# A change to a kernel

A Trainium2 kernel in raw Bass. Each change is traced through the code before it is run; then its result is given, and at the end why.

## The inputs

From the reference program:

~~~python
kernel_name = 'mk_xattn_ffn_d2_seqx_r4_1ce000'
~~~

The reference program's inputs, by name, type and shape:

~~~text
x: float32 [16, 128, 256]
ctx_1024: float32 [16, 128, 256]
L0_xattn_igate_kernel: float32 [768, 4]
L0_xattn_igate_bias: float32 [4]
L0_xattn_fgate_kernel: float32 [768, 4]
L0_xattn_fgate_bias: float32 [4]
L0_xattn_outnorm_scale: float32 [256]
L0_ffn_w_gate: float32 [768, 256]
L0_ffn_w_up: float32 [768, 256]
L0_ffn_w_down: float32 [256, 768]
L1_xattn_w_q: float32 [256, 256]
L1_xattn_b_q: float32 [256]
L1_xattn_w_k: float32 [256, 256]
L1_xattn_b_k: float32 [256]
L1_xattn_w_v: float32 [256, 256]
L1_xattn_b_v: float32 [256]
L1_xattn_w_o: float32 [256, 256]
L1_xattn_b_o: float32 [256]
L1_ffn_w_router: float32 [256, 8]
L1_ffn_wi: float32 [8, 256, 1024]
L1_ffn_wo: float32 [8, 1024, 256]
~~~

## The kernel

This version passes the check below. Parts that the changes do not touch are left out, as marked.

~~~python
from contextlib import ExitStack
import numpy as np
import concourse.bass as bass
from concourse import mybir
F32 = mybir.dt.float32
BF16 = mybir.dt.bfloat16
I32 = mybir.dt.int32
U32 = mybir.dt.uint32
I16 = mybir.dt.int16
U16 = mybir.dt.uint16
ALU = mybir.AluOpType
ACT = mybir.ActivationFunctionType
# ... lines 13 to 42 left out
def at(t, b):
    if isinstance(b, int):
# ... lines 45 to 49 left out
def free_after(eng, sem, b, per=1):
    if isinstance(b, int) and b < 2:
        return
    eng.wait_ge(sem, (b - 1) * per)
def build(nc, A, out, STOP=99):
    x_d = A["x"].rearrange("b s d -> s b d")
    ctx_d = A["ctx_1024"].rearrange("b s d -> s b d")
    NB, S, D = A["x"].shape
# ... lines 58 to 74 left out
    with ctx:
# ... lines 76 to 103 left out
        X = sb("X", [P, NB, D])
# ... lines 105 to 112 left out
        arena = sb("arena", [P, 2 * FT * NB * S])
# ... lines 114 to 121 left out
        HALF = FT * NB * S
# ... lines 123 to 132 left out
        CX = view(HALF, NB, D)
# ... lines 134 to 150 left out
        QT = view(9216, 2, KD, P)
        AO = view(9728, 2, D)
        AT = view(10240, 2, KD, P)
        HT = view(0, 2, NFT, ROWS)
        XE = view(5120, 2, 3, RW)
        XET = view(6704, 2, KD, ROWS)
        YG = view(7984, 3, D)
        SEL = view(8752, 2 * NB * SELW // 2).bitcast(BF16).rearrange("p (u b c) -> p u b c", u=2, b=NB)
        XR = view(12160, NB, RW)
        WI = view(16384, 2, KD, NF)
        WO = view(20480, 2, NFT, D)
        wgate_f = view(12088, 6 * 2 * NH0 + P)
        wgate_g = wgate_f[:, 0:6 * 2 * NH0].rearrange("p (k g) -> p k g", k=6)
        ST = sb("ST", [P, NB * NH0, 6])
        mean = sb("mean", [P, NB * NH0])
        rstd = sb("rstd", [P, NB * NH0])
        s1 = sb("s1", [P, NB * NH0])
        s2 = sb("s2", [P, NB * NH0])
        s3 = sb("s3", [P, NB * NH0])
        var = sb("var", [P, NB * NH0])
        lnv = sb("lnv", [P, NB * NH0])
        yv = sb("yv", [P, NB * NH0])
        GA = view(HALF + 4096 + 4608 + 2048, NB, 2 * NH0)
        AG = sb("AG", [P, NB, 2 * NH0])
        MAu = sb("MAu", [P, 2, 2 * NH0])
        lf = view(11120, NB, NH0)
        az = view(11184, NB, NH0)
        ez = view(11248, NB, NH0)
        Acol = view(11312, NB, NH0)
        aT = view(10736, P)[0:NB * NH0]
        mT = view(10864, P)[0:NB * NH0]
        zT = view(10992, P)[0:NB * NH0]
        nm = sb("nm", [P, NB, NH0])
        nmx = view(11376, NB, NH0)
        den = sb("den", [P, 2, NB * NH0])
        am = sb("am", [P, 2, 24])
        gm = sb("gm", [P, 2])
        gr = sb("gr", [2, 2])
        gd = sb("gd", [2, 2])
        sc = sb("sc", [P, 24])
        wam, wsc, winv = (view(10304 + 144 * n, 3, 48) for n in range(3))
        rm = sb("rm", [P, 2, NH1])
        rs = sb("rs", [P, 2, NH1])
        LG = XR[:, :, D:]
        r1 = sb("r1", [P, NB])
        gates = sb("gates", [P, TOPK, NB])
        gcol = sb("gcol", [P, 2, 3])
        num = sb("num", [P, 2, 3])
        token = sb("token", [P, NE, 3], U32)
        RT = [XIT[:, 256 * n:256 * n + 256] for n in range(5)]
        OH, pos, tmp = (RT[n].rearrange("p (k b e) -> p k b e", k=TOPK, b=NB) for n in (0, 1, 2))
        tot, inc = (RT[n].rearrange("p (g e k t) -> p g e k t", g=NG, e=NE, k=TOPK) for n in (3, 4))
        q1 = XIT[:, 1280:1408].rearrange("p (b e) -> p b e", b=NB)
        rank8 = XIT[:, 1408:1536].rearrange("p (b e) -> p b e", b=NB)
        place = XIT[:, 1536:1664].rearrange("p (b e) -> p b e", b=NB)
        shift = XIT[:, 1664:1792].rearrange("p (b e) -> p b e", b=NB)
        segm = XIT[:, 1792:2048]
        OHb = XIT[:, 2048:2176].bitcast(BF16)
        placeb = XIT[:, 2176:2240].bitcast(BF16).rearrange("p (b e) -> p b e", b=NB)
        LW = XIT[:, 2240:2368].rearrange("p (b e) -> p b e", b=NB)
        cidx_f = XIT[:, 2368:2368 + SELW]
        ids_f = XIT[:, 2560:2560 + 2 * NB].rearrange("p (b c) -> p b c", b=NB)
        pA = ctx.enter_context(nc.psum_tensor("pA", [P, 4, 512], F32))
        pB = ctx.enter_context(nc.psum_tensor("pB", [P, 2, 512], F32))
        pC = ctx.enter_context(nc.psum_tensor("pC", [P, 2, 512], F32))
        ps = [pA[:, i, :] for i in range(4)] + [pB[:, i, :] for i in range(2)] + [pC[:, i, :] for i in range(2)]
        S_ = {}
        class Sems:
            def __getitem__(self, name):
                if name not in S_:
                    S_[name] = sem(name)
                return S_[name]
        s = Sems()
        block = ctx.enter_context(nc.Block())
        def chain(eng, name):
            count = [0]
            def link(ins):
                count[0] += 1
                ins.then_inc(s[name], 1)
                eng.wait_ge(s[name], count[0])
# ... lines 231 to 237 stand in the diff
            return t[:, :, :].rearrange("p m k -> p (m k)")[:, cols(b, WB)]
        def H_b(b):
            return H[:, cols(b, NH0), :].rearrange("p h d -> p (h d)")
        def F_b(t, b):
            return t[:, :, cols(b, P)]
        @block.sync
        def _(sp):
            def bcast(dst, src):
                sp.dma_start(dst, src.partition_broadcast(P)).then_inc(s["small_in"], 16)
            def late(dst, src):
                sp.dma_start(dst, src.partition_broadcast(P)).then_inc(s["late_in"], 16)
            def quarter(dst, src, q, name):
                sp.dma_start(dst[:, 4 * q:4 * q + 4, :], src[:, 4 * q:4 * q + 4, :]).then_inc(s[name], 16)
            for q in range(XQ):
                quarter(X, x_d, q, f"x_in{q}")
            gk = wgate_g
            sp.dma_start(gk[:, :, 0:NH0], A["L0_xattn_igate_kernel"].rearrange("(k p) h -> p k h", p=P)).then_inc(s["small_in"], 16)
            sp.dma_start(gk[:, :, NH0:], A["L0_xattn_fgate_kernel"].rearrange("(k p) h -> p k h", p=P)).then_inc(s["small_in"], 16)
            bcast(gb[:, 0:NH0], A["L0_xattn_igate_bias"])
            bcast(gb[:, NH0:], A["L0_xattn_fgate_bias"])
            quarter(CX, ctx_d, 0, "c_in")
            quarter(CX, ctx_d, 1, "c_in")
            quarter(CX, ctx_d, 2, "c_in")
            quarter(CX, ctx_d, 3, "c_in")
            sp.dma_start(WN[:, 0, :].rearrange("p (t d) -> p t d", t=FT), A["L0_ffn_w_up"].rearrange("(t p) d -> p t d", p=P)).then_inc(s["wbig_in"], 16)
            sp.dma_start(WN[:, 1, :].rearrange("p (t d) -> p t d", t=FT), A["L0_ffn_w_gate"].rearrange("(t p) d -> p t d", p=P)).then_inc(s["wbig_in"], 16)
            sp.dma_start(WN[:, 2, :].rearrange("p (t d) -> p t d", t=KD), A["L0_ffn_w_down"].rearrange("(t p) d -> p t d", p=P)).then_inc(s["wbig_in"], 16)
            late(oscale[:, :], A["L0_xattn_outnorm_scale"])
            late(bv[:, :], A["L1_xattn_b_v"])
            late(bo[:, :], A["L1_xattn_b_o"])
            sp.dma_start(bk[:, :], A["L1_xattn_b_k"].rearrange("(k p) -> p k", p=P), allow_slow_non_contiguous=True).then_inc(s["late_in"], 16)
            sp.dma_start(bq[:, :], A["L1_xattn_b_q"].rearrange("(k p) -> p k", p=P), allow_slow_non_contiguous=True).then_inc(s["late_in"], 16)
            sp.dma_start(wrt[:, :, :], A["L1_ffn_w_router"].rearrange("(k p) e -> p k e", p=P)).then_inc(s["late_in"], 16)
            for n, nme in ((1, "k"), (2, "v"), (0, "q"), (3, "o")):
                sp.dma_start(LN[:, n], A[f"L1_xattn_w_{nme}"].rearrange("(k p) d -> p k d", p=P)).then_inc(s[f"w{nme}_in"], 16)
            if STOP <= 1:
                sp.wait_ge(s["dump"], 1)
                sp.dma_start(out.rearrange("b s d -> s b d"), X[:, :, :]).then_inc(s["out_done"], 16)
                sp.wait_ge(s["out_done"], 16)
                return
            def ctx_again(b, u, h):
                if isinstance(b, int) and b < 2:
                    sp.wait_ge(s["tr2_done"], NB)
                free_after(sp, s["tr4_done"], b)
                sp.dma_start(Cu[:, u, :], at(ctx_d, b)).then_inc(s[f"ctx_in{u}"], 16)
            steps(sp, NB, [(ctx_again, 0)])
            if STOP <= 3:
                sp.wait_ge(s["dump"], 1)
                sp.dma_start(out.rearrange("b s d -> s b d"), X[:, :, :]).then_inc(s["out_done"], 16)
                sp.wait_ge(s["out_done"], 16)
                return
            def weights_in(e, u, h):
                if isinstance(e, int) and e < 2:
                    sp.wait_ge(s["gm_ready"], 4)
                free_after(sp, s["h_done"], e, NFT)
                sp.dma_start(WI[:, u], A["L1_ffn_wi"][bass.ds(e, 1)].squeeze(0).rearrange("(k p) f -> p k f", p=P)).then_inc(s[f"wi_in{u}"], 16)
            def weights_out(e, u, h):
                free_after(sp, s["ec_done"], e, 3)
                sp.dma_start(WO[:, u], A["L1_ffn_wo"][bass.ds(e, 1)].squeeze(0).rearrange("(k p) f -> p k f", p=P)).then_inc(s[f"wo_in{u}"], 16)
            weights_in(0, 0, 0)
            weights_out(0, 0, 0)
            weights_in(1, 1, 0)
            weights_out(1, 1, 0)
            for q in range(XQ):
                sp.wait_ge(s["x3_ready"], 4 * q + 4)
                sp.dma_start(out.rearrange("b s d -> s b d")[:, 4 * q:4 * q + 4, :], X[:, 4 * q:4 * q + 4, :]).then_inc(s["x3_out"], 16)
            xr = xr_d.rearrange("(b p) d -> p b d", p=P)
            for q in range(XQ):
                sp.wait_ge(s["xr_ready"], 2 * q + 2)
                sp.dma_start(xr[:, 4 * q:4 * q + 4, 0:D], XR[:, 4 * q:4 * q + 4, 0:D]).then_inc(s["xr_out"], 16)
            sp.wait_ge(s["probs"], 1)
            sp.dma_start(xr[:, :, D:], LG[:, :, :]).then_inc(s["xr_out"], 16)
            def both(e, u, h):
                if isinstance(e, int) and e < 2:
                    return
                weights_in(e, u, h)
                weights_out(e, u, h)
            steps(sp, NE, [(both, 0)])
            sp.wait_ge(s["rows_out"], 16 * 3 * NE)
            sp.wait_ge(s["x3_out"], 16 * XQ)
        @block.gpsimd
        def _(pool):
            link = chain(pool, "pool_chain")
            nc.gpsimd.memset(ones[:, :], 1.0)
            nc.gpsimd.memset(onesb[:, :], 1.0)
            nc.gpsimd.memset(ids[:, :], 0.0)
            nc.gpsimd.memset(zT[:, :], 0.0)
            nc.gpsimd.memset(V[:, :, :, DH1:], 1.0)
            nc.gpsimd.memset(Vf[:, NB * VW:], 0.0)
            nc.gpsimd.memset(wgate_f[:, 6 * 2 * NH0:], 0.0)
            nc.gpsimd.memset(wrt_f[:, KD * NE:], 0.0)
            nc.gpsimd.memset(VU[:, :, :, DH0:], 1.0)
            nc.gpsimd.memset(VUf[:, :, VUW:], 0.0)
            link(nc.gpsimd.memset(ident[:, :], 0.0))
            nc.gpsimd.affine_select(out=ident[:, :], in_=ident[:, :], compare_op=ALU.not_equal, fill=1.0,
                                    base=0, pattern=[[-1, P]], channel_multiplier=1)
            nc.gpsimd.affine_select(out=tri[:, :], in_=ones[:, :], compare_op=ALU.is_ge, fill=0.0,
                                    base=0, pattern=[[1, P]], channel_multiplier=-1)
            nc.gpsimd.affine_select(out=stri[:, :], in_=onesb[:, :], compare_op=ALU.is_gt, fill=0.0,
                                    base=0, pattern=[[1, P]], channel_multiplier=-1)
            nc.gpsimd.iota(pidx[:, 0:1], pattern=[[0, 1]], base=0, channel_multiplier=1).then_inc(s["consts"], 1)
            def w_scale(b, u, h):
                pool.wait_ge(s["w_step"], 5 * b + 5)
                nc.gpsimd.tensor_tensor(W_b(b), W_b(b), S_b(wsc, b).unsqueeze(2).broadcast_to([P, WB, BLK]), ALU.mult).then_inc(s["w_q"], 1)
            steps(pool, W1, [(w_scale, 0)])
            def causal(b, u, h):
                pool.wait_ge(s["c_ready"], b + 1)
                nc.gpsimd.tensor_tensor(HC[:, u], HC[:, u], tri[:, :].unsqueeze(1).broadcast_to([P, NH0, P]), ALU.mult).then_inc(s["c_masked"], 1)
            def copy_v(b, u, h):
                free_after(pool, s["av_done"], b)
                c = at(CX, b).rearrange("p (h d) -> p h d", h=NH0)
                nc.gpsimd.tensor_tensor(VU[:, u, :, 0:DH0], c, ones[:, 0:DH0].unsqueeze(1).broadcast_to([P, NH0, DH0]), ALU.mult).then_inc(s["v_copied"], 1)
            pool.wait_ge(s["c_in"], 16 * XQ)
            steps(pool, NB, [(copy_v, 0), (causal, 0)])
            for b in range(W1, NB):
                w_scale(b, b % 2, b // 2)
            pool.wait_ge(s["late_in"], 16 * 6)
            def h_scale(b, u, h):
                pool.wait_ge(s["h_normed"], b + 1)
                pool.wait_ge(s["last_normed"], b + 1)
                nc.gpsimd.tensor_tensor(H_b(b), H_b(b), oscale[:, :], ALU.mult).then_inc(s["h_scaled"], 1)
            steps(pool, NB, [(h_scale, 0)])
            if STOP <= 1:
                return
            def v_bias(b, u, h):
                pool.wait_ge(s["kv_copied"], b + 1)
                v = at(V, b)[:, :, 0:DH1]
                nc.gpsimd.tensor_tensor(v, v, bv[:, :].rearrange("p (h d) -> p h d", h=NH1), ALU.add).then_inc(s["v_biased"], 1)
            steps(pool, NB, [(v_bias, 0)])
            if STOP <= 2:
                return
            def split_keys(b, u, h):
                if isinstance(b, int) and b == 0:
                    pool.wait_ge(s["down_done"], NB)
                free_after(pool, s["scores"], b)
                for r in range(2):
                    last = nc.gpsimd.tensor_tensor(KM[:, u, :, r, :], KT[:, :, cols(b, P)], par[:, r:r + 1].unsqueeze(2).broadcast_to([P, KD, P]), ALU.mult)
                last.then_inc(s["km_ready"], 1)
            def add_bo(b, u, h):
                pool.wait_ge(s["xn3"], b + 1)
                nc.gpsimd.tensor_tensor(at(X, b), at(X, b), bo[:, :], ALU.add).then_inc(s["bo_added"], 1)
            steps(pool, NB, [(split_keys, 0), (add_bo, 0)])
            if STOP <= 3:
                return
            nc.gpsimd.iota(rank8[:, :, :], pattern=[[0, NB], [-1, NE]], base=NE, channel_multiplier=0,
                           allow_small_or_imprecise_dtypes=True)
            nc.gpsimd.iota(cidx_f, pattern=[[1, SELW]], base=1, channel_multiplier=0, allow_small_or_imprecise_dtypes=True)
            nc.gpsimd.iota(ids_f[:, :, 0], pattern=[[P, NB]], base=-NB * P, channel_multiplier=0, allow_small_or_imprecise_dtypes=True)
            nc.gpsimd.iota(ids_f[:, :, 1], pattern=[[0, NB]], base=0, channel_multiplier=1, allow_small_or_imprecise_dtypes=True)
            pool.wait_ge(s["o_done"], NB)
            nc.gpsimd.memset(XE[:, :, :, :], 0.0)
            nc.gpsimd.memset(YG[:, :, :], 0.0)
            link(nc.gpsimd.iota(segm[:, :], pattern=[[0, NG * NE], [1, TOPK * TG]], base=0,
                                channel_multiplier=0, allow_small_or_imprecise_dtypes=True))
            nc.gpsimd.tensor_scalar(segm[:, :], segm[:, :], 1.0, None, ALU.min).then_inc(s["tables"], 1)
            def indirect(e, c, dram, sbuf, gather):
                n = P if c < 2 else ROWS - 2 * P
                where = bass.IndirectOffsetOnAxis(ap=token[0:n, e, c:c + 1], axis=0)
                if gather:
                    return nc.gpsimd.indirect_dma_start(out=sbuf[0:n, c, :], out_offset=None, in_=dram, in_offset=where,
                                                        bounds_check=NB * S - 1, oob_is_err=False)
                return nc.gpsimd.indirect_dma_start(out=dram, out_offset=where, in_=sbuf[0:n, c, :], in_offset=None,
                                                    bounds_check=NB * S - 1, oob_is_err=False)
            pool.wait_ge(s["xr_out"], 16 * (XQ + 1))
            pool.wait_ge(s["x3_out"], 16 * XQ)
            for t in range(NE + 3):
                if t < NE:
                    pool.wait_ge(s["token_ready"], t + 1)
                    if t >= 2:
                        pool.wait_ge(s["xe_tr"], t - 1)
                        pool.wait_ge(s["gcol_ready"], t - 1)
                    for c in range(3):
                        indirect(t, c, xr_d, XE[:, t % 2], True).then_inc(s[f"xe_in{t % 2}"], 16)
                e = t - 3
                if e >= 0:
                    if e >= 1:
                        pool.wait_ge(s["rows_out"], 16 * 3 * e)
                    for c in range(3):
                        indirect(e, c, out_rows, YG, True).then_inc(s["yg_in"], 16)
                    for c in range(3):
                        pool.wait_ge(s["y_ready"], 3 * e + c + 1)
                        indirect(e, c, out_rows, YG, False).then_inc(s["rows_out"], 16)
        @block.scalar
        def _(act):
            link = chain(act, "act_chain")
            def rsqrt(k, n):
                act.wait_ge(s["ln_var"], k + 1)
                link(nc.scalar.activation(lnv[:, 0:n], var[:, 0:n], ACT.Ln))
                nc.scalar.activation(yv[:, 0:n], lnv[:, 0:n], ACT.Exp, scale=-0.5).then_inc(s["ln_y"], 1)
            rsqrt(0, NB)
            def copy_t(b, u, h):
                act.wait_ge(s["tr_done"], b + 1)
                free_after(act, s["g_done"], b)
                nc.scalar.activation(XCT[:, u], ps[u][:, :].rearrange("p (k n) -> p k n", k=4), ACT.Copy).then_inc(s["xct_ready"], 1)
            steps(act, NB, [(copy_t, 0)])
            act.wait_ge(s["fgate_dve"], 1)
# ... lines 434 to 472 left out
            def gate_chunk(c):
                for f in range(FT):
                    evacuate(G, "gate", c, f)
                    if f < 4 and not (isinstance(c, int) and c == 3):
# ... lines 477 to 487 left out
            def up_chunk(c):
                for f in range(FT):
# ... lines 490 to 493 left out
                    early = isinstance(c, int) and c == 0 and f < 2
# ... lines 495 to 503 left out
                    if u == 1 and not (isinstance(c, int) and c == 3 and f == 3):
# ... lines 505 to 539 left out
                for e in range(2):
                    act.wait_ge(s["s_sub"], 2 * b + e + 1)
                    part = PR[:, u, e * NH1 // 2:(e + 1) * NH1 // 2, :]
                    nc.scalar.activation(part, part, ACT.Exp).then_inc(s["p_ready"], 1)
            def pt_copy(b, u, groups):
                for g in groups:
                    act.wait_ge(s["pt_tr"], b * 4 + g + 1)
                    nc.scalar.activation(PT[:, u, 4 * g:4 * g + 4, :], pC[:, g % 2, :].rearrange("p (k n) -> p k n", k=4), ACT.Copy).then_inc(s["pt_ready"], 1)
            def pt_first(b, u, h):
                free_after(act, s["pv_done"], b)
                pt_copy(b, u, (0, 1))
            def pt_third(b, u, h):
                pt_copy(b, u, (2,))
            def pt_last(b, u, h):
                pt_copy(b, u, (3,))
            def at_copy(b, u, h):
                act.wait_ge(s["a_tr"], b + 1)
                free_after(act, s["o_done"], b)
                nc.scalar.activation(AT[:, u], ps[4][:, 0:2 * P].rearrange("p (k n) -> p k n", k=2), ACT.Copy).then_inc(s["at_ready"], 1)
            steps(act, NB, [(exps, 2), (xt_copy, 0), (pt_first, 2), (q_out, 0), (pt_third, 2), (at_copy, 3), (pt_last, 2)])
            rsqrt(4, NB)
            if STOP <= 3:
                return
            def xt4(c, u, h):
                act.wait_ge(s["d_tr"], c + 1)
                free_after(act, s["d_lg"], c)
                nc.scalar.activation(XCT[:, u], ps[u][:, :].rearrange("p (k n) -> p k n", k=4), ACT.Copy).then_inc(s["d_xt"], 1)
            steps(act, NB // 2, [(xt4, 0)])
            act.wait_ge(s["lg_sub"], 1)
            nc.scalar.activation(LG[:, :, :], LG[:, :, :], ACT.Exp).then_inc(s["lg_exp"], 1)
            def xet(e, u, h):
                act.wait_ge(s["xe_tr"], e + 1)
                free_after(act, s["h_done"], e, NFT)
                for k in range(KD):
                    last = nc.scalar.activation(XET[:, u, k, :], ps[k][:, 0:ROWS], ACT.Copy)
                last.then_inc(s["xet_ready"], 1)
            def relu(e, u, h):
                free_after(act, s["ec_done"], e, 3)
                for f in range(NFT):
                    act.wait_ge(s["h_done"], e * NFT + f + 1)
                    nc.scalar.activation(HT[:, u, f, :], ps[2 + f % 2][:, 0:ROWS], ACT.Relu).then_inc(s["h_relu"], 1)
            steps(act, NE, [(relu, 1), (xet, 0)])
        @block.vector
        def _(dve):
            link = chain(dve, "dve_chain")
            V_ = nc.vector
            def moments(k, n, N, factor=None):
                st = ST[:, 0:n, :]
                m0, m1, v0, v1 = (st[:, :, c] for c in (1, 4, 2, 5))
                V_.tensor_tensor(s1[:, 0:n], m0, m1, ALU.add)
                V_.tensor_tensor(s3[:, 0:n], v0, v1, ALU.add)
                link(V_.tensor_tensor(s2[:, 0:n], m0, m1, ALU.subtract))
                V_.tensor_scalar(mean[:, 0:n], s1[:, 0:n], 0.5, None, ALU.mult)
                V_.tensor_scalar(s3[:, 0:n], s3[:, 0:n], 1.0 / N, EPS if factor is None else 0.0, ALU.mult, ALU.add)
                link(V_.scalar_tensor_tensor(out=lnv[:, 0:n], in0=s2[:, 0:n], scalar=0.25, in1=s2[:, 0:n], op0=ALU.mult, op1=ALU.mult))
                if factor is None:
                    V_.tensor_tensor(var[:, 0:n], s3[:, 0:n], lnv[:, 0:n], ALU.add).then_inc(s["ln_var"], 1)
                else:
                    link(V_.tensor_tensor(s1[:, 0:n], s3[:, 0:n], lnv[:, 0:n], ALU.add))
                    link(V_.tensor_tensor(s1[:, 0:n], s1[:, 0:n], factor, ALU.mult))
                    link(V_.tensor_tensor(s1[:, 0:n], s1[:, 0:n], factor, ALU.mult))
                    V_.tensor_scalar(var[:, 0:n], s1[:, 0:n], EPS, None, ALU.add).then_inc(s["ln_var"], 1)
                dve.wait_ge(s["ln_y"], k + 1)
                link(V_.tensor_tensor(s1[:, 0:n], yv[:, 0:n], yv[:, 0:n], ALU.mult))
                link(V_.tensor_tensor(s1[:, 0:n], s1[:, 0:n], var[:, 0:n], ALU.mult))
                link(V_.tensor_scalar(s1[:, 0:n], s1[:, 0:n], -0.5, 1.5, ALU.mult, ALU.add))
                link(V_.tensor_tensor(rstd[:, 0:n], s1[:, 0:n], yv[:, 0:n], ALU.mult))
                if factor is not None:
                    link(V_.tensor_tensor(rstd[:, 0:n], rstd[:, 0:n], factor, ALU.mult))
            def normed(dst, b):
                return V_.tensor_scalar(dst, at(X, b), mean[:, cols(b, 1)], rstd[:, cols(b, 1)], ALU.subtract, ALU.mult)
            dve.wait_ge(s["consts"], 1)
            link(V_.tensor_scalar(pidx[:, 1:2], pidx[:, 0:1], 16, None, ALU.bitwise_and))
            V_.tensor_scalar(par[:, 0:1], pidx[:, 1:2], 0.0, None, ALU.is_equal)
            link(V_.tensor_scalar(par[:, 1:2], pidx[:, 1:2], 0.0, None, ALU.is_gt))
            for q in range(XQ):
                dve.wait_ge(s[f"x_in{q}"], 16)
                for b in range(4 * q, 4 * q + 4):
                    last = V_.bn_stats(ST[:, b, :], X[:, b, :])
            link(last)
            moments(0, NB, D)
            dve.wait_ge(s["small_in"], 16 * 4)
            V_.tensor_tensor(wgate_g[:, 2:4, :], wgate_g[:, 2:4, :], wgate_g[:, 4:6, :], ALU.add).then_inc(s["gw_ready"], 1)
            dve.wait_ge(s["c_in"], 16 * XQ)
            def copy_ctx(b, u, h):
                free_after(dve, s["tr_done"], b)
                V_.tensor_copy(Cu[:, u, :], at(CX, b))
            def norm1(b, u, h):
                normed(T[:, u, :], b).then_inc(s["xln_ready"], 1)
            def w_max(b, u, h):
                if isinstance(b, int) and b == 0:
                    dve.wait_ge(s["wbig_in"], 16 * 3)
                V_.tensor_reduce(S_b(wam, b), W_b(b), AX.X, ALU.max, apply_absolute_value=True).then_inc(s["w_step"], 1)
            def w_scale(b, u, h):
                dve.wait_ge(s["w_step"], 5 * b + 1)
                V_.tensor_scalar(S_b(wsc, b), S_b(wam, b), 1.0 / 7.0, TINY, ALU.mult, ALU.max).then_inc(s["w_step"], 1)
            def w_round(b, u, h):
                w, in_ = W_b(b), S_b(winv, b)
                dve.wait_ge(s["w_step"], 5 * b + 2)
                V_.reciprocal(in_, S_b(wsc, b)).then_inc(s["w_step"], 1)
                dve.wait_ge(s["w_step"], 5 * b + 3)
                V_.tensor_tensor(w, w, in_.unsqueeze(2).broadcast_to([P, WB, BLK]), ALU.mult).then_inc(s["w_step"], 1)
                dve.wait_ge(s["w_step"], 5 * b + 4)
                V_.tensor_scalar(w, w, ROUND, -ROUND, ALU.add, ALU.add).then_inc(s["w_step"], 1)
            def first_part(fn):
                return lambda b, u, h: None if isinstance(b, int) and b >= W1 else fn(b, u, h)
            steps(dve, NB, [(first_part(w_max), 4), (copy_ctx, 0), (first_part(w_scale), 4), (norm1, 0), (first_part(w_round), 4)])
            dve.wait_ge(s["g_done"], NB)
            V_.tensor_tensor(GA[:, :, :], ps[6][:, 0:NB * 2 * NH0].rearrange("p (b g) -> p b g", b=NB), gb[:, :].unsqueeze(1).broadcast_to([P, NB, 2 * NH0]),
                             ALU.add).then_inc(s["ga_ready"], 1)
            dve.wait_ge(s["ga_ready"], 1)
            fg, ig = GA[:, :, NH0:], GA[:, :, 0:NH0]
            V_.scalar_tensor_tensor(out=az[:, :, :], in0=fg, scalar=-1.0, in1=fg, op0=ALU.mult, op1=ALU.max).then_inc(s["fgate_dve"], 1)
            link(V_.tensor_scalar(lf[:, :, :], fg, 0.0, None, ALU.min))
            dve.wait_ge(s["fgate_act"], 1)
            V_.tensor_tensor(lf[:, :, :], lf[:, :, :], ez[:, :, :], ALU.subtract).then_inc(s["fgate_dve"], 1)
            dve.wait_ge(s["fgate_pe"], 1)
            cs = ps[7][:, 256:256 + NB * NH0].rearrange("p (b h) -> p b h", h=NH0)
            V_.tensor_tensor(AG[:, :, NH0:], ig, cs, ALU.subtract)
            V_.tensor_tensor(Acol[:, :, :], ig, cs, ALU.subtract).then_inc(s["fgate_dve"], 1)
            dve.wait_ge(s["fgate_pe"], 2)
            link(V_.tensor_copy(aT[:, :], ps[7][0:NB * NH0, 0:P]))
            V_.tensor_tensor_scan(mT[:, :], zT[:, :], aT[:, :], -3e38, ALU.add, ALU.max).then_inc(s["fgate_dve"], 1)
            dve.wait_ge(s["fgate_pe"], 3)
            mcol = ps[7][:, P:P + NB * NH0].rearrange("p (b h) -> p b h", h=NH0)
            link(V_.tensor_copy(AG[:, :, 0:NH0], mcol))
            V_.tensor_tensor(nmx[:, :, :], cs, AG[:, :, 0:NH0], ALU.add).then_inc(s["fgate_dve"], 1)
            def norm2(b, u, h):
                free_after(dve, s["tr2_done"], b)
                free_after(dve, s["decay"], b)
                free_after(dve, s["mb_done"], b)
                V_.tensor_copy(MAu[:, u, :], at(AG, b))
                V_.tensor_copy(Cu[:, u, :], at(CX, b))
                normed(T[:, u, :], b).then_inc(s["xln2_ready"], 1)
            def copy_c(b, u, h):
                dve.wait_ge(s["tr2_done"], b + 1)
                free_after(dve, s["qk_done"], b)
                if isinstance(b, int) and b < 2:
                    dve.wait_ge(s["g_done"], NB)
                V_.tensor_scalar(XCT[:, u, 0:2], ps[u][:, 0:2 * P].rearrange("p (k n) -> p k n", k=2), 0.125, None, ALU.mult)
                V_.tensor_copy(XCT[:, u, 2:4], ps[u][:, 2 * P:4 * P].rearrange("p (k n) -> p k n", k=2)).then_inc(s["c_copied"], 1)
            def weigh(b, u, h):
                dve.wait_ge(s["qk_done"], b + 1)
                dve.wait_ge(s["decay"], b + 1)
                free_after(dve, s["av_done"], b)
                V_.scalar_tensor_tensor(out=HC[:, u].rearrange("p (r k) n -> p r (k n)", r=2), in0=HD[:, u].rearrange("p (r k) n -> p r (k n)", r=2),
                                        scalar=1.0, in1=pB[:, :, 0:2 * P], op0=ALU.min, op1=ALU.mult).then_inc(s["c_ready"], 1)
            def head_stats(b, u, h):
                dve.wait_ge(s["u_copied"], b + 1)
                for n in range(NH0):
                    last = V_.bn_stats(ST[:, cols(b * NH0 + n, 1), :].squeeze(1), at(HU, b)[:, n, 0:DH0])
                last.then_inc(s["hst"], 1)
            def weights_rest(b, u, h):
                if isinstance(b, int) and b < NB - W1:
                    w_max(W1 + b, u, h)
                    w_scale(W1 + b, u, h)
                    w_round(W1 + b, u, h)
            steps(dve, NB, [(weights_rest, 1), (copy_c, 1), (norm2, 0), (weigh, 2), (head_stats, 4)])
            dve.wait_ge(s["hst"], NB)
            dve.wait_ge(s["fgate_act"], 2)
            dve.wait_ge(s["u_copied"], NB)
            d = [den[:, n, :].rearrange("p (b h) -> p b h", h=NH0) for n in range(2)]
            rowsum = HU[:, :, :, DH0]
            link(V_.scalar_tensor_tensor(out=d[0], in0=rowsum, scalar=-1.0, in1=rowsum, op0=ALU.mult, op1=ALU.max))
            link(V_.tensor_tensor(d[1], d[0], nm[:, :, :], ALU.max))
            link(V_.tensor_scalar(d[0], d[1], 1e-6, None, ALU.add))
            link(V_.reciprocal(d[1], d[0]))
            moments(1, NB * NH0, DH0, den[:, 1, :])
# ... lines 708 to 747 left out
            def gate_chunk(c):
                for f in range(FT):
                    if f < 4 and not (isinstance(c, int) and c == 3):
# ... lines 751 to 775 left out
            def up_chunk(c):
                for j in range(4):
# ... lines 778 to 780 left out
                    if not (isinstance(c, int) and c == 0 and j < 1):
# ... lines 782 to 957 left out
        def _(pe):
# ... lines 959 to 996 left out
            def scores0(b, u, h):
                pe.wait_ge(s["c_copied"], b + 1)
                if not (isinstance(b, int) and b < 1):
# ... lines 1000 to 1004 left out
            def values0(b, u, h):
# ... lines 1006 to 1008 left out
                if isinstance(b, int) and b == 0:
# ... lines 1010 to 1055 left out
            def gate_chunk(c):
                pe.wait_ge(s["xit_ready"], 4 * c + 4)
                for f in range(FT):
                    if not (isinstance(c, int) and c == 0):
                        pe.wait_ge(s["gate_out"], (c - 1) * FT + f + 1)
                    product(wgtT, "gate", c, f)
                    if f < 4 and not (isinstance(c, int) and c == 3):
# ... lines 1063 to 1069 left out
            def up_chunk(c):
                for f in range(FT):
                    if isinstance(c, int):
# ... lines 1073 to 1081 left out
            def turn4(b, u, h):
                pe.wait_ge(s[f"ctx_in{u}"], (h + 1) * 16)
                if isinstance(b, int) and b == 0:
# ... lines 1085 to 1110 left out
            def c_turn(b, u, h):
                pe.wait_ge(s["xn3"], b + 1)
                if isinstance(b, int) and b < 4:
# ... lines 1114 to 1131 left out
            def scores_first(b, u, h):
                pe.wait_ge(s["qt_ready"], b + 1)
                pe.wait_ge(s["km_ready"], b + 1)
                if not (isinstance(b, int) and b < 1):
# ... lines 1136 to 1139 left out
            def turn_group(b, u, g):
                if not (isinstance(b, int) and 4 * b + g < 2):
# ... lines 1142 to 1156 left out
            def values_first(b, u, h):
                if not (isinstance(b, int) and b < 1):
# ... lines 1159 to 1168 left out
            def a_turn(b, u, h):
                pe.wait_ge(s["ao_ready"], b + 1)
                if isinstance(b, int) and b + 3 >= NB:
# ... lines 1172 to 1203 left out
            def e_tokens(e, u, h):
                pe.wait_ge(s["sel_ready"], e + 1)
                if not (isinstance(e, int) and e < 1):
# ... lines 1207 to 1213 left out
            def e_turn(e, u, h):
                pe.wait_ge(s[f"xe_in{u}"], (h + 1) * 48)
                if not (isinstance(e, int) and e < 1):
# ... lines 1217 to 1222 left out
            def e_hidden(e, u, h):
                pe.wait_ge(s["xet_ready"], e + 1)
                pe.wait_ge(s[f"wi_in{u}"], (h + 1) * 16)
                for f in range(NFT):
                    if not (isinstance(e, int) and e * NFT + f < 2):
# ... lines 1228 to 1231 left out
            def e_out(e, u, h):
                pe.wait_ge(s["h_relu"], (e + 1) * NFT)
                pe.wait_ge(s[f"wo_in{u}"], (h + 1) * 16)
                if not (isinstance(e, int) and e < 1):
# ... lines 1236 to 1262 left out
~~~

## The check

Each version is built for the chip and then run in the instruction-level simulator with its race detector on. The run must end, and the outputs must be finite and agree with the reference within bounds. A version can fail by a data race, a semaphore race, a deadlock, NaN or inf, wrong values, a read of memory that it has not written, or a refusal by the build. The simulator fills memory that was never written with NaN and refuses most reads of bytes that still belong to an earlier tile. The race detector takes semaphore waits and drains, with what follows from them, as order. Queue order serves between TensorE's matmuls and transposes, except in the row-tile case below; on another engine it does not order a compute instruction's write after an earlier compute instruction's read, whatever the distance. It also counts as data races, when nothing orders them, two engines on one PSUM bank and 32-partition quadrant, reads included; two matmuls from different row tiles of one tiling mode into one bank and quadrant; and two Pool instructions in which different Q7 cores both read or both write the same 16 partitions, the cores being counted from each operand's start partition. A wait on an engine's compute instruction covers its earlier compute instructions. Most reads of SBUF or PSUM bytes last written under another tensor's name are refused, padding included.

## Change 1, to the kernel above

~~~diff
--- before.py
+++ after.py
@@ -231,7 +231,7 @@
             return link
         XQ = 4
         WB = 3 * 48 // NB
-        W1 = NB - 3
+        W1 = NB - 5
         def W_b(b):
             return WN[:, :, :].rearrange("p m (k c) -> p (m k) c", c=BLK)[:, cols(b, WB), :]
         def S_b(t, b):
~~~

### Trace

1. One hunk, one line: `W1 = NB - 3` becomes `W1 = NB - 5`. `x_d` is loaded as four quarters of four, so NB = 16, `WB = 3 * 48 // NB` = 9, and W1 goes from 13 to 11. It reaches four printed places: Pool's `steps(pool, W1, [(w_scale, 0)])`, Pool's `for b in range(W1, NB)`, DVE's `first_part`, and DVE's `weights_rest`. Touched are WN, `wam`, `wsc`, `winv` and the semaphores `w_step` and `w_q`. No shape or address changes.

2. Indices if every `b` is a Python integer. DVE would do blocks 0..10 in the first pipeline and `W1 + b` = 11..15 for b = 0..4 in the second. Pool would do 0..10, then 11..15. Each block gives `w_step` five increments (one from `w_max`, one from `w_scale`, three from `w_round`), so 16 blocks give 80, which meets Pool's last wait `5 * b + 5` = 80. The partition of the work is sound under that premise.

3. Is the premise true? `at` tests `isinstance(b, int)`, and weights are read with `bass.ds(e, 1)`, so `steps` evidently passes non-integer values for its middle trips. The body of `steps` is left out. The guards give the shape: integers at the ends, a rolled loop between. `a_turn` tests `b + 3 >= NB`, which fits a drain of as many trips as the greatest lag, 3 there, beginning at trip NB.

4. First pipeline: `first_part(w_max)` has lag 4, so trip i handles block i - 4. On that shape the integer tail is trips 16..19, blocks 12..15. Old W1 = 13 suppressed 13, 14 and 15, all integers. New W1 = 11 must also suppress 11 and 12. Block 12 is in the tail and is suppressed. Block 11 comes at trip 15, the last trip of the steady loop, where `b` is a register.

5. For a register, `isinstance(b, int) and b >= W1` is false and `fn(b, u, h)` runs. So block 11 is quantised in the first pipeline after all, and `w_step` stands at 5 * 12 = 60 when that pipeline ends.

6. Second pipeline: `weights_rest` has lag 1 and acts on integer `b < 5`. At b = 0 it runs `w_max(11)`, `w_scale(11)`, `w_round(11)` again. `w_max` writes `S_b(wam, 11)` and takes `w_step` to 61. `w_scale` then does `dve.wait_ge(s["w_step"], 5 * b + 1)`, that is 56, already met at 60. Its read of `wam` is thus not held behind the new write.

7. Does the DVE queue order that pair anyway? The Trainium skill's VectorE page says that the drain between operations does not make a same-engine read after a write safe, and that a semaphore is needed. The waits 57, 58 and 59 are equally stale, so `winv` and the in-place WN passes lose their order as well. The next block, 12, waits for 61, already reached by the repeated block 11's first increment, so its chain is early too.

8. Front of the second pipeline: b = 3 and 4 arrive at trips 4 and 5. The greatest lag is 4, so a ramp of four trips has integers only for b = 0, 1, 2, exactly what the old W1 used. With such a ramp blocks 14 and 15 are never treated; `w_step` would end at 60 + 15 = 75 and Pool's wait for 80 would never be met. A ramp longer by two trips would cover b = 3 and 4. The ramp's length is in the omitted lines, so this second fault is possible and not settled.

9. Pool's side: its first `steps` waits reach 5 * 10 + 5 = 55, met by the first pipeline. The explicit loop begins after all `causal` work, so it does not meet DVE early. The scale buffers keep their places at columns 9b to 9b + 8, which end at 144; nothing leaves its view.

10. Weighing: the integer guards bound how far W1 may move, and 11 lies beyond the integer tail of a lag-4 stage. The doubled block 11 makes stale waits in the early trips of the second pipeline, ahead of the starvation on Pool at its later loop. The forecast is an unordered read of `wam` after `w_max`, a data race; a hang is the next candidate, and a pass remains if `steps` peels more trips at both ends than the guards suggest.

Verdict before the run: it fails with a data race (chance of passing: 23 in 100).

### Result

The version failed with a data race.

~~~text
RaceCondition: Single-core race (core 0)
READ(arena) without proper synchronization with prior op WRITE(arena) which is DVE instruction #137, but this READ is only synchronized with DVE instructions through #132.
Prior Instruction I-2230 : DVE TensorReduce out=[dt.float32@arena_set+10403:[[24576, 128], [1, 9]]] in=[dt.float32@arena_set+19552:[[24576, 128], [32, 9], [1, 32]]] op=AluOpType.max axis=AxisListType.X apply_absolute_value=True  update:S[w_step]++1
Current Instruction I-2232 : DVE TensorScalarPtr wait:S[w_step]>=56 out=[dt.float32@arena_set+10547:[[24576, 128], [1, 9]]] in=[dt.float32@arena_set+10403:[[24576, 128], [1, 9]], 0.14285714285714285, 0.000000000001] op0=AluOpType.mult reverse0=False op1=AluOpType.max reverse1=False apply_transpose=False is_tensor_scalar_addr=False is_scalar_tensor_tensor=False is_tensor_tensor_scan=False negate_second_output=False  update:S[w_step]++1
~~~

## Trying a fix

Steps 4 to 6 found it: `arena_set+10403` is `wam` column 99, block 11; the read waits for `w_step` 56, reached in the first pipeline. A repair must give that pipeline integer indices and keep `weights_rest` within `b < 3`, the indices proven before.

~~~diff
--- before.py
+++ after.py
@@ -644,5 +644,9 @@
             def first_part(fn):
                 return lambda b, u, h: None if isinstance(b, int) and b >= W1 else fn(b, u, h)
-            steps(dve, NB, [(first_part(w_max), 4), (copy_ctx, 0), (first_part(w_scale), 4), (norm1, 0), (first_part(w_round), 4)])
+            for t in range(NB + 4):
+                for fn, lag in ((first_part(w_max), 4), (copy_ctx, 0), (first_part(w_scale), 4), (norm1, 0), (first_part(w_round), 4)):
+                    b = t - lag
+                    if 0 <= b < NB:
+                        fn(b, b % 2, b // 2)
             dve.wait_ge(s["g_done"], NB)
             V_.tensor_tensor(GA[:, :, :], ps[6][:, 0:NB * 2 * NH0].rearrange("p (b g) -> p b g", b=NB), gb[:, :].unsqueeze(1).broadcast_to([P, NB, 2 * NH0]),
@@ -691,8 +695,9 @@
                 last.then_inc(s["hst"], 1)
             def weights_rest(b, u, h):
-                if isinstance(b, int) and b < NB - W1:
-                    w_max(W1 + b, u, h)
-                    w_scale(W1 + b, u, h)
-                    w_round(W1 + b, u, h)
+                if isinstance(b, int) and b < 3:
+                    for n in range(W1 + 2 * b, min(W1 + 2 * b + 2, NB)):
+                        w_max(n, u, h)
+                        w_scale(n, u, h)
+                        w_round(n, u, h)
             steps(dve, NB, [(weights_rest, 1), (copy_c, 1), (norm2, 0), (weigh, 2), (head_stats, 4)])
             dve.wait_ge(s["hst"], NB)
~~~

With integers the first pipeline stops at block 10 and `w_step` at 55. Indices 0, 1 and 2 of `weights_rest` then take blocks 11 and 12, 13 and 14, and 15, each once, so every wait counts its own block and the total is 80, as Pool needs. The order of stages stays. Left-out readers of `w_q` may still rest on W1 or on incidental order; a pass is likely. Chance of passing: 88 in 100.

The patched version passed the check.

The run confirms that each block is now treated once; the patched version was not run on a chip. The patch cures the fault and keeps `W1 = NB - 5`. It gives up the first pipeline's `steps` form for a written-out loop. "A repair must give that pipeline integer indices" is too strong: any stage lag that makes block 11 an integer index would do. No run tested the first hunk without the `weights_rest` hunk, so the need for the second is not proven.

## Why change 1 failed

The case turns on counting waits: a wait for at least a count does not order what follows it after a later, repeated increment if the count was already reached. The message applies this rule, and the Trainium skill's VectorE page agrees that the drain does not make a same-engine read after a write safe. Before the change, `W1 = NB - 3` protected the lines, since each skipped block came as an integer.

A chip is harmed too (not run). Even in order, the second pass finds a maximum of about 7 in the rounded block and stores a scale of about 1, so the original scale is lost.

The trace in hindsight. The forecast was right. Steps 4 to 6 decided it. They rested on the left-out body of `steps`; the message bears out the double pass. The second fault of step 8 stays open: the patched version asks `weights_rest` for b = 0, 1 and 2 alone, so its run does not show whether b = 3 and 4 arrive as integers. The hang needs both to be missing. With b = 3 reached and b = 4 not, the final count would be 60 + 5 * 4 = 80, because the repeated block 11 adds five; Pool's wait for 80 would be met and block 15 left untreated. The waits 56 to 59 and 61 recount correctly.

To carry over. When a split point between two pipelines moves and the skip is guarded by `isinstance(b, int)`, check that every index to be skipped in the first, and every index that an integer guard must let through in the second, arrives as an integer at that stage's lag; an item done twice also leaves counting waits already met.
